# A change to a kernel

A Trainium2 kernel in raw Bass. Each change is traced through the code before it is run; then its result is given, and at the end why.

## The inputs

The reference program's inputs, by name, type and shape:

~~~text
L0_attn_x: float32 [16, 512, 128]
L0_attn_norm1_w: float32 [128]
L0_attn_in_proj_w: float32 [548, 128]
L0_attn_conv_w: float32 [288, 4]
L0_attn_conv_b: float32 [288]
L0_attn_A_log: float32 [4, 16]
L0_attn_dt_bias: float32 [4]
L0_attn_D: float32 [4]
L0_attn_out_proj_w: float32 [128, 256]
L0_attn_norm2_w: float32 [128]
L0_attn_gate_w: float32 [352, 128]
L0_attn_up_w: float32 [352, 128]
L0_attn_down_w: float32 [128, 352]
L0_ffn_weight_q: int8 [128, 128]
L0_ffn_weight_scale: float32 [128]
L0_ffn_bias: float32 [128]
~~~

## The kernel

This version passes the check below. Parts that the changes do not touch are left out, as marked.

~~~python
from contextlib import ExitStack
import numpy as np
import concourse.bass as bass
from concourse import mybir
ALU = mybir.AluOpType
ACT = mybir.ActivationFunctionType
AX = mybir.AxisListType
F32 = mybir.dt.float32
BF16 = mybir.dt.bfloat16
I8 = mybir.dt.int8
I32 = mybir.dt.int32
P = 128
NB, SEQ = 16, 512
BP = 2
PAIRS = NB // BP
T = BP * SEQ
NT = T // P
CB = SEQ // P
NH, DH, NS = 4, 64, 16
DI = NH * DH
NF = 352
FT = [128, 128, 96]
SUB = 32
NSUB = P // SUB
TAPS = 4
BCW = T // 4
ROUND = 1.5 * 2.0 ** 23
TWO_PI = 6.283185
BIG = 1e35
SEM_DMA = 16
C_CW, C_CB, C_BCW, C_BCB, C_D, C_DTB, C_ALOG, C_PHASE, C_N1, C_N2 = 0, 8, 10, 14, 15, 17, 18, 19, 20, 21
N_COLS = 22
R_ID, R_ONES, R_MASK, R_ALOG, R_WS, R_BIAS, R_SELB, R_SELC = 0, 1, 2, 3, 4, 5, 6, 10
N_ROWS = 14
def reused(engine, sem, n):
    if not (isinstance(n, int) and n == 0):
        engine.wait_ge(sem, n)
def build(nc, x, w_in, w_rep, w_gu, w_out, w_down, w_q, cols, rows, out):
    x_t = x.rearrange("b (c p) d -> (b c) p d", p=P)
    out_t = out.rearrange("b (c p) d -> (b c) p d", p=P)
    with ExitStack() as ctx:
        def sb(name, shape, dt=F32):
            return ctx.enter_context(nc.sbuf_tensor(name, shape, dt))
        def ps(name, shape, dt=F32):
            return ctx.enter_context(nc.psum_tensor(name, shape, dt))
        def sems(names):
            return [ctx.enter_context(nc.semaphore(n)) for n in names.split()]
        win = sb("win", [P, 2 * DI + 2 * NS])
        wrep = sb("wrep", [P, P])
        wgu = sb("wgu", [P, 2, NF])
# ... lines 51 to 61 left out
        tiny = sb("tiny", [P, 1])
# ... lines 63 to 68 left out
        xn = sb("xn", [P, 2, NT, P])
        xr = sb("xr", [P, NT, P])
        hn = sb("hn", [P, NT, P])
# ... lines 72 to 76 left out
        hst = sb("hst", [P, 2, NT])
# ... lines 78 to 88 left out
        lam = sb("lam", [P, T])
# ... lines 90 to 93 left out
        kf = sb("kf", [P, BP, SEQ])
# ... lines 95 to 103 left out
        hnT = sb("hnT", [P, T])
# ... lines 105 to 108 left out
        W0 = ps("W0", [P, T])
        W1 = ps("W1", [P, T])
        W2 = ps("W2", [P, T])
        X = ps("X", [P, 2, DI])
        Y = ps("Y", [P, SEQ])
# ... lines 114 to 138 left out
        ident = row[:, R_ID, :]
        loads = [(win, w_in), (wrep, w_rep), (wgu, w_gu), (wo, w_out), (wd, w_down), (wq8, w_q),
                 (col, cols), (row, rows)]
        ALL_CONST = SEM_DMA * len(loads)
        POOL_SET_FIRST = 6
        POOL_SET = POOL_SET_FIRST + NSUB - 1
        def c(k, n=1):
            return col[:, k:k + n]
        block = ctx.enter_context(nc.Block())
        def stages(engine, stage):
            stage(-1, 1)
            stage(0, 0)
            with engine.Fori(1, PAIRS - 4, 2) as k:
                stage(k, 1)
                stage(k + 1, 0)
            for k in range(PAIRS - 3, PAIRS):
                stage(k, k % 2)
        def has_cur(k):
            return not isinstance(k, int) or k >= 0
        def has_next(k):
            return not isinstance(k, int) or k + 1 < PAIRS
        def has_norm(k):
            return not isinstance(k, int) or k + 2 < PAIRS
        def has_load(k):
            return not isinstance(k, int) or k + 3 < PAIRS
        def chunks(a):
            return a.rearrange("p (c t) -> p c t", t=P) if len(a.shape) == 2 else a.rearrange("p b (c t) -> p (b c) t", t=P)
        @block.sync
        def _(sp_):
            def tokens(t, q, first=0, n=NT):
                return t[bass.ds(q * NT + first, n)].rearrange("c p d -> p c d")
# ... lines 170 to 172 left out
            def load_x(m):
                sp_.wait_ge(xn_ready, NT * m)
                sp_.dma_start(xa[:], tokens(x_t, m)).then_inc(xa_in, SEM_DMA)
            load_x(1)
            def stage(k, par):
                if has_cur(k):
                    reused(sp_, res_ready, 2 * k)
                    sp_.dma_start(xf[:], tokens(x_t, k)).then_inc(xf_in, SEM_DMA)
                if has_load(k):
                    load_x(k + 3)
                if has_cur(k):
                    for b in range(BP):
                        sp_.wait_ge(res_ready, 2 * k + b + 1)
                        sp_.dma_start(tokens(out_t, k, CB * b, CB), res[:, CB * b:CB * b + CB]).then_inc(out_done, SEM_DMA)
            stages(sp_, stage)
            sp_.wait_ge(out_done, SEM_DMA * BP * PAIRS)
        @block.gpsimd
        def _(pool):
            TT = nc.gpsimd.tensor_tensor
            nc.gpsimd.memset(mhalf[:], -0.5).then_inc(pool_set, 1)
            nc.gpsimd.memset(eps[:, 0, :], 1e-5).then_inc(pool_set, 1)
            nc.gpsimd.memset(eps[:, 1, :], 1e-6).then_inc(pool_set, 1)
            nc.gpsimd.memset(tiny[:], 1e-6).then_inc(pool_set, 1)
            nc.gpsimd.memset(quarter[:], TWO_PI / 4).then_inc(pool_set, 1)
            nc.gpsimd.memset(xrT[:], 0.0).then_inc(pool_set, 1)
            def norm_factors(m):
                pool.wait_ge(mean_var, NT * (m + 1))
                TT(st[:, 0, :], mv[:, :, 1], eps[:, 0, :], ALU.add).then_inc(rstd_t, 1)
                pool.wait_ge(rstd_t, m + 1)
                TT(st[:, 1, :], st[:, 0, :], mhalf[:], ALU.pow).then_inc(rstd, 1)
                pool.wait_ge(rstd, m + 1)
                TT(st[:, 2, :], st[:, 1, :], st[:, 1, :], ALU.mult).then_inc(r1_t, 1)
                pool.wait_ge(r1_t, 3 * m + 1)
                TT(st[:, 3, :], st[:, 2, :], mv[:, :, 1], ALU.mult).then_inc(r1_t, 1)
                pool.wait_ge(r1_t, 3 * m + 2)
                TT(st[:, 3, :], st[:, 3, :], eps[:, 1, :], ALU.add).then_inc(r1_t, 1)
                pool.wait_ge(r1_t, 3 * m + 3)
                TT(st[:, 4, :], st[:, 3, :], mhalf[:], ALU.pow).then_inc(r1, 1)
            pool.wait_ge(pool_set, 3)
            norm_factors(0)
            for i in range(1, NSUB):
                nc.gpsimd.memset(qc[:, :, i, 0:SUB * i], 0.0).then_inc(pool_set, 1)
            pool.wait_ge(pool_set, POOL_SET)
            def stage(k, par):
                n = k + 1
                if has_norm(k):
                    norm_factors(k + 2)
                if has_next(k):
                    pool.wait_ge(lam_ready, n + 1)
                    TT(lam[:], lam[:], dt[:], ALU.mult).then_inc(kw, 1)
                if has_next(k):
                    pool.wait_ge(big_ready, n + 1)
                    reused(pool, g_mm, 2 * NH * n)
                    sub = "p c (k t) -> p (c k) t"
                    bigs = big[:].rearrange(sub, t=SUB)
                    TT(kc[:].rearrange(sub, t=SUB), bigs,
                       bigs[:, :, SUB // 2 - 1:SUB // 2].broadcast_to([P, NT * NSUB, SUB]), ALU.subtract).then_inc(kc_diff, 1)
                    for i in range(NSUB):
                        s0 = SUB * i
                        piv = s0 + SUB // 2 - 1
                        TT(qc[:, :, i, s0:], big[:, :, piv:piv + 1].broadcast_to([P, NT, P - s0]), big[:, :, s0:],
                           ALU.subtract).then_inc(qc_diff, 1)
                    reused(pool, keT_mm, 2 * n)
                    TT(ke[:], big[:], big[:, :, P - 1:P].broadcast_to([P, NT, P]), ALU.subtract).then_inc(ke_diff, 1)
                if has_next(k):
                    pool.wait_ge(ke_exp, n + 1)
                    pool.wait_ge(kf_ready, n + 1)
                    TT(ke[:], ke[:], chunks(kf[:]), ALU.mult).then_inc(ke_ready, 1)
                    pool.wait_ge(q0_exp, n + 1)
                    pool.wait_ge(qf, n + 1)
                    TT(q0[:], q0[:], chunks(qs[:]), ALU.mult).then_inc(q0_ready, 1)
                if has_cur(k):
                    pool.wait_ge(g_scaled, NT * (k + 1))
                    TT(g[:], g[:], row[:, R_WS, :].unsqueeze(1).broadcast_to([P, NT, P]), ALU.mult).then_inc(g_wscaled, 1)
                    pool.wait_ge(g_wscaled, k + 1)
                    TT(g[:], g[:], row[:, R_BIAS, :].unsqueeze(1).broadcast_to([P, NT, P]), ALU.add).then_inc(g_bias, 1)
                    pool.wait_ge(g_ready, k + 1)
                    pool.wait_ge(xf_in, SEM_DMA * (k + 1))
                    reused(pool, out_done, SEM_DMA * BP * k)
                    for b in range(BP):
                        cc = slice(CB * b, CB * b + CB)
                        pool.wait_ge(s_ready, 2 * k + b + 1)
                        TT(g[:, cc], g[:, cc], h[:, cc], ALU.mult).then_inc(sg_done, 1)
                        pool.wait_ge(sg_done, 2 * k + b + 1)
                        TT(res[:, cc], g[:, cc], xf[:, cc], ALU.add).then_inc(res_ready, 1)
            stages(pool, stage)
        @block.tensor
        def _(pe):
            mm, transpose = nc.tensor.matmul, nc.tensor.transpose
            def project_sequence(W, w, par, b):
                return mm(W[:, SEQ * b:SEQ * b + SEQ], w, xrT[:, par, b, TAPS - 1:], start=True, stop=True)
            def project(W, w, par, sem):
                for b in range(BP):
                    i_ = project_sequence(W, w, par, b)
                i_.then_inc(sem, 1)
            def spread(W, sel, sem):
                for j in range(4):
                    i_ = mm(W[:, BCW * j:BCW * j + BCW], sel[:, j, :], bcn[:], start=True, stop=True)
                i_.then_inc(sem, 1)
            def u_to_tokens(half, n, par, W):
                for j in range(CB):
                    for c_ in range(2):
                        t0 = (half * CB + j) * P
                        i_ = transpose(W[:, DI * j + P * c_:DI * j + P * c_ + P], u[:, par, c_, t0:t0 + P], ident)
                i_.then_inc(uT_mm, 1)
            def keys_to_tokens(k, b):
                for j in range(CB):
                    i_ = transpose(Y[:, P * j:P * j + P], ke[:, CB * b + j, :], ident)
                i_.then_inc(keT_mm, 1)
            def scores(k, b):
                for hh in range(NH):
                    r = slice(32 * hh, 32 * hh + 32)
                    G = (W1, W2)[hh // 2][:, SEQ * (hh % 2):SEQ * (hh % 2) + SEQ]
                    for i in range(NSUB):
                        for j in range(CB):
                            i_ = mm(G[SUB * i:SUB * i + SUB, P * j:P * j + P], kc[r, CB * b + j, SUB * i:SUB * i + SUB],
                                    qc[r, CB * b + j, i, :], start=True, stop=True)
                    i_.then_inc(g_mm, 1)
            def state_terms(k, b, j):
                if j == 0:
                    pe.wait_ge(keT_ready, 2 * k + b + 1)
                    pe.wait_ge(uT_ready, 2 * k + 2)
                    reused(pe, state, 3 * (2 * k + b))
                if j == 2:
                    pe.wait_ge(state, 3 * (2 * k + b) + 2)
                for hh in range(NH):
                    i_ = mm(X[32 * hh:32 * hh + 32, j % 2, DH * hh:DH * hh + DH],
                            keT[:, j, 32 * hh:32 * hh + 32], uT[:, CB * b + j, DH * hh:DH * hh + DH],
                            start=True, stop=True)
                i_.then_inc(ku_mm, 1)
            def outputs_within(k, b, c_):
                if b:
                    pe.wait_ge(skip_added, 4 * k + c_ + 1)
                pe.wait_ge(gs_ready, NH * (2 * k + b) + 2 * c_ + 2)
                for e in range(2):
                    hh = 2 * c_ + e
                    for j in range(CB):
                        mm(W0[DH * e:DH * e + DH, SEQ * c_ + P * j:SEQ * c_ + P * j + P],
                           uT[:, CB * b + j, DH * hh:DH * hh + DH], gs[:, hh, P * j:P * j + P], start=(j == 0),
                           stop=(j == 0), skip_group_check=True)
            def outputs_from_state(k, b, c_):
                for j in range(1, CB):
                    if not c_:
                        pe.wait_ge(q0_ready, k + 1)
                        pe.wait_ge(state, 3 * (2 * k + b) + j)
                    i_ = mm(W0[:, SEQ * c_ + P * j:SEQ * c_ + P * j + P], sbd[:, j - 1, P * c_:P * c_ + P],
                            q0[:, CB * b + j, :], start=False, stop=True, skip_group_check=True)
                i_.then_inc(o_mm, 1)
            def output_projection(k, par, b):
                W = (Y, W0)[b]
                for j in range(CB):
                    for c_ in range(2):
                        i_ = mm(W[:, P * j:P * j + P], u[:, par, c_, SEQ * b + P * j:SEQ * b + P * j + P], wo[:, c_, :],
                                start=(c_ == 0), stop=(c_ == 1))
                i_.then_inc(out_mm, 1)
            def quantised_branch(k, par, b):
                if b == 0:
                    pe.wait_ge(h_ready, 2 * k + 1)
                else:
                    pe.wait_ge(g_scaled, NT * k + CB)
                for j in range(CB):
                    i_ = mm(Y[:, P * j:P * j + P], xqT[:, par, SEQ * b + P * j:SEQ * b + P * j + P], wq[:],
                            start=True, stop=True)
                i_.then_inc(gq_mm, 1)
            def gate_up(k, W, which, f):
                w = FT[f]
                for b in range(BP):
                    if which == 0 and f == 0:
                        pe.wait_ge(hnT_ready, 2 * k + b + 1)
                    i_ = mm(W[0:w, SEQ * b:SEQ * b + SEQ], wgu[:, which, P * f:P * f + w], hnT[:, SEQ * b:SEQ * b + SEQ],
                            start=True, stop=True)
                i_.then_inc(gu_mm, 1)
            pe.wait_ge(dve_set, 5)
            pe.wait_ge(act_set, 7)
            pe.wait_ge(pool_set, POOL_SET_FIRST)
            def stage(k, par):
                n, nxt = k + 1, 1 - par
                cur, has_n = has_cur(k), has_next(k)
                if has_n:
                    pe.wait_ge(xr_ready, n + 1)
                    reused(pe, dt_ready, n)
                    if cur:
                        reused(pe, s_ready, 2 * k)
                    for b in range(BP):
                        for j in range(CB * b, CB * b + CB):
                            i_ = transpose(W0[:, P * j:P * j + P], xr[:, j, :], ident)
                        i_.then_inc(xrT_mm, 1)
                if cur:
                    project_sequence(W1, win[:, P:DI], par, 1).then_inc(z_mm, 1)
                if has_n:
                    for j in range(4):
                        b, t0 = divmod(BCW * j, SEQ)
                        if t0 == 0:
                            pe.wait_ge(xrT_ready, 2 * n + b + 1)
# ... lines 367 to 373 left out
                    if cur:
                        pe.wait_ge(sz_ready, 2 * k + 2)
                    project_sequence(W0, wrep[:], nxt, 1).then_inc(dt_mm, 1)
                    if not cur:
                        project(W1, win[:, DI:DI + P], nxt, u_mm)
# ... lines 379 to 385 left out
                if has_n:
                    pe.wait_ge(bc_sq, n + 1)
                    mm(Y[:, 0:BCW], row[:, R_ONES, :], bcs[:], start=True, stop=True).then_inc(ss_mm, 1)
                if cur:
                    state_terms(k, 0, 0)
# ... lines 391 to 422 left out
                if has_n:
# ... lines 424 to 426 left out
                    else:
                        pe.wait_ge(u_conv, 6 * n + 3)
                    spread(W1, row[:, R_SELB:R_SELB + 4, :], rep_mm)
                    if not cur:
                        pe.wait_ge(u_conv, 6 * n + 6)
                    spread(W2, selc[:], rep_mm)
                if cur:
                    pe.wait_ge(yg_ready, 4 * k + 4)
                    output_projection(k, par, 1)
                if cur:
                    quantised_branch(k, par, 0)
                if cur and has_n:
                    pe.wait_ge(kb, n + 1)
                    project(W1, win[:, DI:DI + P], nxt, u_mm)
                    pe.wait_ge(qf, n + 1)
                    project(W2, win[:, DI + P:2 * DI], nxt, u_mm)
                if cur:
                    pe.wait_ge(h_ready, 2 * k + 2)
                    for b in range(BP):
                        pe.wait_ge(hn_ready, 2 * k + b + 1)
                        for j in range(CB * b, CB * b + CB):
                            i_ = transpose(W0[:, P * j:P * j + P], hn[:, j, :], ident)
                        i_.then_inc(hnT_mm, 1)
                    gate_up(k, W0, 0, 0)
                    if has_n:
                        pe.wait_ge(u_conv, 6 * n + 3)
                    gate_up(k, W1, 1, 0)
                    pe.wait_ge(gsilu, 3 * k + 1)
                    gate_up(k, W0, 1, 1)
                    quantised_branch(k, par, 1)
                    if has_n:
                        pe.wait_ge(u_conv, 6 * n + 6)
                    gate_up(k, W2, 0, 1)
                if has_n and not cur:
                    pe.wait_ge(qf, n + 1)
                    project(W2, win[:, 0:P], nxt, z_mm)
                if has_n:
                    pe.wait_ge(u_ready, 2 * n + 2)
                    if cur:
                        pe.wait_ge(ff_ready, 3 * k + 1)
                    else:
                        pe.wait_ge(kb, n + 1)
                    u_to_tokens(0, n, nxt, W1)
                if cur:
                    pe.wait_ge(gsilu, 3 * k + 2)
                    gate_up(k, W2, 0, 2)
                    pe.wait_ge(ff_ready, 3 * k + 2)
                    gate_up(k, W0, 1, 2)
                if has_n:
                    if cur:
                        pe.wait_ge(uT_ready, 2 * n + 1)
                    u_to_tokens(1, n, nxt, W1 if cur else W0)
                    if cur:
                        pe.wait_ge(gsilu, 3 * k + 3)
                        project(W2, win[:, 0:P], nxt, z_mm)
                    pe.wait_ge(ke_ready, n + 1)
                    if cur:
                        pe.wait_ge(g_scaled, NT * (k + 1))
                    else:
                        pe.wait_ge(xqT_ready, n + 1)
                    keys_to_tokens(n, 0)
                if cur:
                    pe.wait_ge(ff_ready, 3 * k + 3)
                    for b in range(BP):
                        for j in range(CB * b, CB * b + CB):
                            for f in range(3):
                                w = FT[f]
                                i_ = mm(W0[:, P * j:P * j + P], ff[0:w, f, P * j:P * j + P], wd[0:w, f, :],
                                        start=(f == 0), stop=(f == 2))
                        i_.then_inc(down_mm, 1)
                if has_n:
                    pe.wait_ge(uT_ready, 2 * n + 2)
                    project_sequence(W1, win[:, P:DI], nxt, 0)
            stages(pe, stage)
        @block.scalar
        def _(act):
            A = nc.scalar.activation
            act.wait_ge(const_in, ALL_CONST)
            act.preload_act_table_set("natural_log_exp_and_others")
            A(omega[:], c(C_ALOG), ACT.Exp, scale=0.5).then_inc(act_set, 1)
            A(row[:, R_ALOG, :], row[:, R_ALOG, :], ACT.Exp, scale=-0.5).then_inc(dve_set, 1)
            A(identb[:], ident, ACT.Copy).then_inc(act_set, 1)
            act.wait_ge(pool_set, POOL_SET_FIRST)
            act.wait_ge(act_set, 7)
            def evacuate_keys(k, b):
                act.wait_ge(keT_mm, 2 * k + b + 1)
                reused(act, ku_mm, 3 * (2 * k + b))
                A(keT[:], chunks(Y[:]), ACT.Copy).then_inc(keT_ready, 1)
            def evacuate_u(n, half, W):
                act.wait_ge(uT_mm, 2 * n + half + 1)
                A(uT[:, CB * half:CB * half + CB, :], W[:].rearrange("p (c d) -> p c d", d=DI), ACT.Copy).then_inc(uT_ready, 1)
            def squares(k, b):
                act.wait_ge(h_ready, 2 * k + b + 1)
                for j in range(CB * b, CB * b + CB):
                    A(hn[:, j, :], h[:, j, :], ACT.Square, accum_out=hst[:, 0, j:j + 1]).then_inc(h_sq, 1)
            def scale_quantised(k, par, b):
                act.wait_ge(gq_mm, 2 * k + b + 1)
                if b == 0:
                    reused(act, res_ready, 2 * k)
                for j in range(CB):
                    A(g[:, CB * b + j, :], Y[:, P * j:P * j + P], ACT.Copy,
                      scale=xscl[:, par, CB * b + j:CB * b + j + 1]).then_inc(g_scaled, 1)
            def last_tap(n, c_, par):
                act.wait_ge(u_mm, 2 * n + c_ + 1)
                A(u[:, par, c_, :], (W1, W2)[c_][:], ACT.Identity, bias=c(C_CB + c_),
                  scale=c(C_CW + TAPS * c_ + TAPS - 1)).then_inc(u_tap, 1)
            def stage(k, par):
                n, nxt = k + 1, 1 - par
                cur, has_n = has_cur(k), has_next(k)
                if not cur:
                    act.preload_act_table_set("silu_and_others")
                if has_n:
                    for b in range(BP):
                        act.wait_ge(xrT_mm, 2 * n + b + 1)
                        A(xrT[:, nxt, b, TAPS - 1:], W0[:, SEQ * b:SEQ * b + SEQ], ACT.Copy).then_inc(xrT_ready, 1)
                if cur:
                    act.wait_ge(z_mm, 2 * k + 2)
                    A(sz[:, 1, :], W1[:], ACT.Silu).then_inc(sz_ready, 1)
                if has_n:
                    act.wait_ge(bc_mm, n + 1)
                    reused(act, bcn_ready, n)
                    A(bc[:], Y[:, TAPS - 1:TAPS - 1 + BCW], ACT.Identity, bias=c(C_BCB), scale=c(C_BCW + TAPS - 1)).then_inc(bc_tap, 1)
                    act.wait_ge(bc_conv, 3 * n + 3)
                    A(bc[:], bc[:], ACT.Silu).then_inc(bc_silu, 1)
# ... lines 551 to 553 left out
                    act.wait_ge(sp_min, n + 1)
                    A(dt[:], dt[:], ACT.Exp).then_inc(sp_exp, 1)
                    act.wait_ge(sp_exp, n + 1)
                    A(dt[:], dt[:], ACT.Ln, bias=1.0).then_inc(sp_ln, 1)
                    if not cur:
                        last_tap(n, 0, nxt)
                    act.wait_ge(dt_ready, n + 1)
                    A(lg[:], dt[:], ACT.Square, scale=omega[:]).then_inc(x2, 1)
                    act.wait_ge(x2, n + 1)
                    A(lg[:], lg[:], ACT.Ln, bias=1.0).then_inc(lg_ready, 1)
                    act.wait_ge(lg_ready, n + 1)
                    A(sr[:], lg[:], ACT.Exp, scale=0.5).then_inc(sr_steps, 1)
                    A(lam[:], lg[:], ACT.Exp, scale=-0.5).then_inc(lam_ready, 1)
                    if not cur:
                        last_tap(n, 1, nxt)
                    act.wait_ge(sr_steps, 3 * n + 1)
                    A(sr[:], sr[:], ACT.Ln, bias=1.0).then_inc(sr_steps, 1)
                    act.wait_ge(sr_steps, 3 * n + 2)
                    A(sr[:], sr[:], ACT.Exp, scale=-1.0).then_inc(sr_steps, 1)
                    for i, (fn, arg) in enumerate(((ACT.Ln, {}), (ACT.Exp, {"scale": 0.5}), (ACT.Ln, {"bias": tiny[:]}),
                                                   (ACT.Exp, {"scale": -1.0}))):
# ... lines 575 to 582 left out
                    act.wait_ge(xqT_mm, n + 1)
                    A(xqT[:, nxt, :], Yb, ACT.Copy).then_inc(xqT_ready, 1)
                if cur:
                    evacuate_keys(k, 1)
                if not has_n:
                    act.preload_act_table_set("natural_log_exp_and_others")
                if has_n:
                    act.wait_ge(frac, n + 1)
                    A(qs[:], th[:, :, 1:], ACT.Sin, scale=TWO_PI).then_inc(qs_ready, 1)
                    A(rk[:], th[:], ACT.Abs).then_inc(fabs, 1)
                    act.wait_ge(fabs, n + 1)
                    A(kf[:], rk[:, :, 0:SEQ], ACT.Sin, scale=-TWO_PI, bias=quarter[:]).then_inc(ks_ready, 1)
                    act.preload_act_table_set("natural_log_exp_and_others")
                    act.wait_ge(kc_diff, n + 1)
                    A(kc[:], kc[:], ACT.Exp, scale=0.5).then_inc(kc_exp, 1)
                if cur:
                    squares(k, 0)
                if has_n:
                    for i in range(NSUB):
                        act.wait_ge(qc_diff, NSUB * n + i + 1)
                        A(qc[:, :, i, SUB * i:], qc[:, :, i, SUB * i:], ACT.Exp, scale=0.5).then_inc(qc_exp, 1)
                    act.wait_ge(ke_diff, n + 1)
                    A(ke[:], ke[:], ACT.Exp, scale=0.5).then_inc(ke_exp, 1)
                    reused(act, o_mm, 4 * n)
                    A(q0[:], big[:], ACT.Exp, scale=-0.5).then_inc(q0_exp, 1)
                    reused(act, state, 6 * n)
                    A(rho[:], big[:, :, P - 1], ACT.Exp, scale=-0.5).then_inc(rho_ready, 1)
                if cur:
                    squares(k, 1)
                    act.wait_ge(h_sq, NT * (k + 1))
                    A(hst[:, 1, :], hst[:, 0, :], ACT.Ln, scale=1.0 / P, bias=tiny[:]).then_inc(h_ln, 1)
                    act.wait_ge(h_ln, k + 1)
                    A(hst[:, 1, :], hst[:, 1, :], ACT.Exp, scale=-0.5).then_inc(h_rstd, 1)
                if cur and has_n:
                    reused(act, out_mm, 2 * k)
                    last_tap(n, 0, nxt)
                if cur:
                    for b in range(BP):
                        act.wait_ge(hnT_mm, 2 * k + b + 1)
                        A(hnT[:, SEQ * b:SEQ * b + SEQ], W0[:, SEQ * b:SEQ * b + SEQ], ACT.Copy).then_inc(hnT_ready, 1)
                if cur and has_n:
                    last_tap(n, 1, nxt)
                act.preload_act_table_set("silu_and_others")
                def gate(f):
                    w = FT[f]
                    act.wait_ge(gu_mm, 6 * k + (1, 4, 5)[f])
                    reused(act, ff_ready, 3 * k + f)
                    A(sg[0:w, :], (W0, W2, W2)[f][0:w, :], ACT.Silu).then_inc(gsilu, 1)
                def silu_u(c_):
                    act.wait_ge(u_conv, 6 * n + 3 * c_ + 3)
                    A(u[:, nxt, c_, :], u[:, nxt, c_, :], ACT.Silu).then_inc(u_ready, 1)
                if cur:
                    gate(0)
                if has_n:
                    silu_u(0)
                if cur:
                    scale_quantised(k, par, 0)
                if has_n:
                    silu_u(1)
                if cur:
                    scale_quantised(k, par, 1)
                if cur:
                    gate(1)
                if has_n:
                    evacuate_u(n, 0, W1)
                if cur:
                    gate(2)
                if has_n:
                    evacuate_u(n, 1, W1 if cur else W0)
                    act.wait_ge(z_mm, 2 * n + 1)
                    A(sz[:, 0, :], W2[:], ACT.Silu).then_inc(sz_ready, 1)
                    evacuate_keys(n, 0)
                if cur:
                    act.wait_ge(g_bias, k + 1)
                    A(g[:], g[:], ACT.Silu).then_inc(g_ready, 1)
            stages(act, stage)
        @block.vector
        def _(dve):
            V = nc.vector
            def token_stats(m):
                dve.wait_ge(xa_in, SEM_DMA * (m + 1))
                reused(dve, mean_var, NT * m)
                for j in range(NT):
                    V.bn_stats(bst[:, j, :], xa[:, j, :]).then_inc(stats, 1)
                reused(dve, r1, m)
                dve.wait_ge(stats, NT * (m + 1))
                V.memset(turn[:], 0.0)
                for j in range(NT):
                    V.bn_aggr(mv[:, j, :], bst[:, j, :]).then_inc(mean_var, 1)
            def normalise(m, par):
                dve.wait_ge(rstd, m + 1)
                for j in range(NT):
                    V.tensor_scalar(xn[:, par, j, :], xa[:, j, :], mv[:, j, 0:1], st[:, 1, j:j + 1], ALU.subtract,
                                    ALU.mult).then_inc(xn_ready, 1)
            def rms_normalise(m, par):
                dve.wait_ge(xn_ready, NT * (m + 1))
                dve.wait_ge(r1, m + 1)
                reused(dve, xrT_mm, 2 * m)
                V.tensor_tensor(xr[:], xn[:, par], st[:, 4, :].unsqueeze(2).broadcast_to([P, NT, P]), ALU.mult).then_inc(xr_ready, 1)
            def token_scales(m, par):
                V.tensor_reduce(st[:, 5, :], xn[:, par], AX.X, ALU.max, apply_absolute_value=True).then_inc(amax, 1)
                dve.wait_ge(amax, m + 1)
                V.tensor_scalar(xscl[:, par, :], st[:, 5, :], 1e-6, 1.0 / 127.0, ALU.max, ALU.mult).then_inc(xscale, 1)
                dve.wait_ge(xscale, m + 1)
                V.reciprocal(st[:, 7, :], xscl[:, par, :]).then_inc(rxs, 1)
            def quantise(m, par):
                dve.wait_ge(rxs, m + 1)
                V.tensor_tensor(hn[:], xn[:, par], st[:, 7, :].unsqueeze(2).broadcast_to([P, NT, P]), ALU.mult).then_inc(xs_t, 1)
            def round_quantised(m):
                dve.wait_ge(xs_t, m + 1)
                reused(dve, xqT_mm, m)
                V.tensor_scalar(xq[:], hn[:], ROUND, ROUND, ALU.add, ALU.subtract).then_inc(xq_ready, 1)
            def convolve(n, par, c_, W):
                dve.wait_ge(u_tap, 2 * n + c_ + 1)
                for i in range(TAPS - 1):
                    sh = TAPS - 1 - i
                    if i:
                        dve.wait_ge(u_conv, 6 * n + 3 * c_ + i)
                    uv = u[:, par, c_, :].rearrange("p (b t) -> p b t", b=BP)[:, :, sh:]
                    V.scalar_tensor_tensor(uv, W[:].rearrange("p (b t) -> p b t", b=BP)[:, :, 0:SEQ - sh],
                                           c(C_CW + TAPS * c_ + i), uv, ALU.mult, ALU.add).then_inc(u_conv, 1)
            mask = row[:, R_MASK, :].unsqueeze(1).broadcast_to([P, CB, P])
            def mask_scores(k, b, heads):
                if 0 in heads:
                    reused(dve, o_mm, 2 * (2 * k + b))
                for hh in heads:
                    dve.wait_ge(g_mm, NH * (2 * k + b) + hh + 1)
                    G = (W1, W2)[hh // 2][:, SEQ * (hh % 2):SEQ * (hh % 2) + SEQ]
                    V.tensor_tensor(chunks(gs[:, hh, :]), chunks(G), mask, ALU.mult).then_inc(gs_ready, 1)
            def advance_state(k, b, js):
                for j in js:
                    dve.wait_ge(ku_mm, 3 * (2 * k + b) + max(j + 1, 2))
                    if j == 0:
                        V.tensor_copy(sbd[:, 0, :], X[:, 0, :]).then_inc(state, 1)
                    else:
                        dve.wait_ge(state, 3 * (2 * k + b) + j)
                        dve.wait_ge(rho_ready, k + 1)
                        V.scalar_tensor_tensor(sbd[:, j, :], sbd[:, j - 1, :], rho[:, CB * b + j:CB * b + j + 1],
                                               X[:, j % 2, :], ALU.mult, ALU.add).then_inc(state, 1)
            def gate_outputs(k, par, b):
                for c_ in range(2):
                    dve.wait_ge(o_mm, 2 * (2 * k + b) + c_ + 1)
                    tt = slice(SEQ * b, SEQ * b + SEQ)
                    V.scalar_tensor_tensor(u[:, par, c_, tt], u[:, par, c_, tt], c(C_D + c_), W0[:, SEQ * c_:SEQ * c_ + SEQ],
                                           ALU.mult, ALU.add).then_inc(skip_added, 1)
                    if b == 0:
                        dve.wait_ge(sz_ready, 2 * k + c_ + 1)
                    dve.wait_ge(skip_added, 2 * (2 * k + b) + c_ + 1)
                    V.tensor_tensor(u[:, par, c_, tt], u[:, par, c_, tt], sz[:, c_, tt], ALU.mult).then_inc(yg_ready, 1)
            def add_mixer(k, par, b):
                cc = slice(CB * b, CB * b + CB)
                dve.wait_ge(out_mm, 2 * k + b + 1)
                if b == 0:
                    reused(dve, sg_done, 2 * k)
                V.tensor_tensor(h[:, cc], chunks((Y[:], W0[:, 0:SEQ])[b]), xn[:, par, cc], ALU.add).then_inc(h_ready, 1)
            def add_down(k, b):
                cc = slice(CB * b, CB * b + CB)
                dve.wait_ge(down_mm, 2 * k + b + 1)
                V.tensor_tensor(h[:, cc], chunks(W0[:])[:, cc], h[:, cc], ALU.add).then_inc(s_ready, 1)
            token_stats(0)
            V.memset(ones[:], 1.0).then_inc(act_set, 1)
            V.memset(reset[:], 1.0).then_inc(act_set, 1)
            V.memset(X[:], 0.0).then_inc(act_set, 1)
            normalise(0, 0)
            rms_normalise(0, 0)
            dve.wait_ge(const_in, ALL_CONST)
            V.tensor_scalar(win[:], win[:], c(C_N1), None, ALU.mult).then_inc(dve_set, 1)
            V.tensor_scalar(wrep[:], wrep[:], c(C_N1), None, ALU.mult).then_inc(dve_set, 1)
            V.tensor_scalar(wgu[:], wgu[:], c(C_N2), None, ALU.mult).then_inc(dve_set, 1)
            V.tensor_copy(wq[:], wq8[:].bitcast(I8)).then_inc(act_set, 1)
            dve.wait_ge(dve_set, 4)
            V.tensor_tensor(selc[:], row[:, R_SELC:R_SELC + 4, :], row[:, R_ALOG, :].unsqueeze(1).broadcast_to([P, 4, P]), ALU.mult).then_inc(dve_set, 1)
            dve.wait_ge(act_set, 6)
            V.memset(reset[:].rearrange("p (c t) -> p c t", t=P)[:, :, 0:1], 0.0).then_inc(act_set, 1)
            dve.wait_ge(act_set, 7)
            token_scales(0, 0)
            def stage(k, par):
# ... lines 760 to 762 left out
                def feed(f):
                    w = FT[f]
                    dve.wait_ge(gu_mm, 6 * k + (2, 3, 6)[f])
                    dve.wait_ge(gsilu, 3 * k + f + 1)
                    V.tensor_tensor(ff[0:w, f, :], sg[0:w, :], (W1, W0, W0)[f][0:w, :], ALU.mult).then_inc(ff_ready, 1)
                if cur and has_norm(k):
                    token_stats(k + 2)
                if has_n:
                    quantise(n, nxt)
                if has_n:
                    dve.wait_ge(bc_tap, n + 1)
                    for i in range(TAPS - 1):
                        if i:
                            dve.wait_ge(bc_conv, 3 * n + i)
                        V.scalar_tensor_tensor(bc[:], Y[:, i:i + BCW], c(C_BCW + i), bc[:], ALU.mult, ALU.add).then_inc(bc_conv, 1)
                    dve.wait_ge(dt_mm, n + 1)
                    reused(dve, kw, n)
                    V.tensor_scalar(dt[:], W0[:], c(C_DTB), 40.0, ALU.add, ALU.min).then_inc(sp_min, 1)
                if cur:
                    mask_scores(k, 0, (0, 1))
                if has_n:
                    round_quantised(n)
                    dve.wait_ge(sp_ln, n + 1)
                    V.scalar_tensor_tensor(dt[:], W0[:], c(C_DTB), dt[:], ALU.add, ALU.max).then_inc(dt_ready, 1)
                    dve.wait_ge(ss_mm, n + 1)
                    V.tensor_scalar(bcs[:], Y[:, 0:BCW], 1e-19, None, ALU.max).then_inc(ss_guard, 1)
# ... lines 789 to 795 left out
                if has_n:
                    dve.wait_ge(lg_ready, n + 1)
                    reused(dve, rho_ready, n)
                    V.tensor_tensor_scan(big[:].rearrange("p c t -> p (c t)"), reset[:], lg[:], 0.0, ALU.mult, ALU.add).then_inc(big_ready, 1)
                if cur:
                    gate_outputs(k, par, 0)
# ... lines 802 to 810 left out
                if has_n:
# ... lines 812 to 815 left out
                    for b in range(BP):
                        V.tensor_copy(th[:, b, 0:1], c(C_PHASE)).then_inc(th_ready, 1)
                        V.tensor_tensor_scan(th[:, b, 1:], ones[:], sr[:, SEQ * b:SEQ * b + SEQ], c(C_PHASE), ALU.mult,
                                             ALU.add).then_inc(th_ready, 1)
                    dve.wait_ge(th_ready, 4 * (n + 1))
                    reused(dve, ks_ready, n)
                    V.tensor_scalar(rk[:], th[:], ROUND, ROUND, ALU.add, ALU.subtract).then_inc(th_round, 1)
                    dve.wait_ge(th_round, n + 1)
                    V.tensor_tensor(th[:], th[:], rk[:], ALU.subtract).then_inc(frac, 1)
                if not cur:
                    convolve(n, nxt, 1, W2)
                if cur:
                    advance_state(k, 1, (0, 1))
                    advance_state(k, 1, (2,))
                    add_mixer(k, par, 0)
                    gate_outputs(k, par, 1)
                if has_n:
                    dve.wait_ge(kw, n + 1)
                    dve.wait_ge(rep_mm, 2 * n + 1)
                    V.tensor_tensor(lam[:], lam[:], W1[:], ALU.mult).then_inc(kb, 1)
                    dve.wait_ge(qs_ready, n + 1)
                    dve.wait_ge(rep_mm, 2 * n + 2)
                    V.tensor_tensor(qs[:].rearrange(flat), qs[:].rearrange(flat), W2[:], ALU.mult).then_inc(qf, 1)
                if cur:
                    add_mixer(k, par, 1)
                if has_n:
                    dve.wait_ge(kb, n + 1)
                    dve.wait_ge(ks_ready, n + 1)
                    V.tensor_tensor(kf[:].rearrange(flat), kf[:].rearrange(flat), lam[:], ALU.mult).then_inc(kf_ready, 1)
                if cur:
                    dve.wait_ge(h_rstd, k + 1)
                    for b in range(BP):
                        cc = slice(CB * b, CB * b + CB)
                        V.tensor_tensor(hn[:, cc], h[:, cc], hst[:, 1, cc].unsqueeze(2).broadcast_to([P, CB, P]),
                                        ALU.mult).then_inc(hn_ready, 1)
                if cur and has_n:
                    convolve(n, nxt, 0, W1)
                    convolve(n, nxt, 1, W2)
                if cur:
                    feed(0)
                if has_norm(k):
                    normalise(k + 2, par)
                if cur:
                    feed(1)
                if has_norm(k):
                    rms_normalise(k + 2, par)
                if cur:
                    feed(2)
                if has_n:
                    dve.wait_ge(kf_ready, n + 1)
                    dve.wait_ge(kc_exp, n + 1)
                    V.scalar_tensor_tensor(kc[:], kc[:], BIG, chunks(kf[:]), ALU.min, ALU.mult).then_inc(kc_ready, 1)
                    dve.wait_ge(qf, n + 1)
                    for i in range(NSUB):
                        s0 = SUB * i
                        dve.wait_ge(qc_exp, NSUB * n + i + 1)
                        i_ = V.scalar_tensor_tensor(qc[:, :, i, s0:], qc[:, :, i, s0:], BIG, chunks(qs[:])[:, :, s0:],
                                                    ALU.min, ALU.mult)
                    i_.then_inc(qc_ready, 1)
# ... lines 875 to 881 left out
def kernel(**inputs):
# ... lines 883 to 902 left out
    cols[:, C_BCW:C_BCW + TAPS] = np.tile(cw[DI:], (4, 1))
    cols[:, C_BCB] = np.tile(cb[DI:], 4)
# ... lines 905 to 926 left out
    aps = [nc.dram_tensor(f"in_{k}", a.shape, mybir.dt.from_np(a.dtype), kind="ExternalInput").ap()
           for k, a in arrays.items()]
    out = nc.dram_tensor("out", v["a_x"].shape, F32, kind="ExternalOutput").ap()
# ... lines 930 to 933 left out
~~~

## The check

Each version is built for the chip and then run in the instruction-level simulator with its race detector on. The run must end, and the outputs must be finite and agree with the reference within bounds. A version can fail by a data race, a semaphore race, a deadlock, NaN or inf, wrong values, a read of memory that it has not written, or a refusal by the build. The simulator fills memory that was never written with NaN and refuses most reads of bytes that still belong to an earlier tile. The race detector takes semaphore waits and drains, with what follows from them, as order. Queue order serves between TensorE's matmuls and transposes, except in the row-tile case below; on another engine it does not order a compute instruction's write after an earlier compute instruction's read, whatever the distance. It also counts as data races, when nothing orders them, two engines on one PSUM bank and 32-partition quadrant, reads included; two matmuls from different row tiles of one tiling mode into one bank and quadrant; and two Pool instructions in which different Q7 cores both read or both write the same 16 partitions, the cores being counted from each operand's start partition. A wait on an engine's compute instruction covers its earlier compute instructions. Most reads of SBUF or PSUM bytes last written under another tensor's name are refused, padding included.

## Change 1, to the kernel above

~~~diff
--- before.py
+++ after.py
@@ -235,6 +235,9 @@
                     reused(pool, keT_mm, 2 * n)
                     TT(ke[:], big[:], big[:, :, P - 1:P].broadcast_to([P, NT, P]), ALU.subtract).then_inc(ke_diff, 1)
                 if has_next(k):
+                    pool.wait_ge(kb, n + 1)
+                    pool.wait_ge(ks_ready, n + 1)
+                    TT(chunks(kf[:]), chunks(kf[:]), chunks(lam[:]), ALU.mult).then_inc(kf_ready, 1)
                     pool.wait_ge(ke_exp, n + 1)
                     pool.wait_ge(kf_ready, n + 1)
                     TT(ke[:], ke[:], chunks(kf[:]), ALU.mult).then_inc(ke_ready, 1)
@@ -319,7 +322,7 @@
                             q0[:, CB * b + j, :], start=False, stop=True, skip_group_check=True)
                 i_.then_inc(o_mm, 1)
             def output_projection(k, par, b):
-                W = (Y, W0)[b]
+                W = (Y[:], W0[:, SEQ:])[b]
                 for j in range(CB):
                     for c_ in range(2):
                         i_ = mm(W[:, P * j:P * j + P], u[:, par, c_, SEQ * b + P * j:SEQ * b + P * j + P], wo[:, c_, :],
@@ -334,14 +337,19 @@
                     i_ = mm(Y[:, P * j:P * j + P], xqT[:, par, SEQ * b + P * j:SEQ * b + P * j + P], wq[:],
                             start=True, stop=True)
                 i_.then_inc(gq_mm, 1)
-            def gate_up(k, W, which, f):
+            def gate_up_sequence(W, which, f, b):
                 w = FT[f]
+                return mm(W[0:w, SEQ * b:SEQ * b + SEQ], wgu[:, which, P * f:P * f + w], hnT[:, SEQ * b:SEQ * b + SEQ],
+                          start=True, stop=True)
+            def gate_up(W, which, f):
                 for b in range(BP):
-                    if which == 0 and f == 0:
-                        pe.wait_ge(hnT_ready, 2 * k + b + 1)
-                    i_ = mm(W[0:w, SEQ * b:SEQ * b + SEQ], wgu[:, which, P * f:P * f + w], hnT[:, SEQ * b:SEQ * b + SEQ],
-                            start=True, stop=True)
+                    i_ = gate_up_sequence(W, which, f, b)
                 i_.then_inc(gu_mm, 1)
+            def h_to_features(k, b):
+                pe.wait_ge(hn_ready, 2 * k + b + 1)
+                for j in range(CB * b, CB * b + CB):
+                    i_ = transpose(W0[:, P * j:P * j + P], hn[:, j, :], ident)
+                i_.then_inc(hnT_mm, 1)
             pe.wait_ge(dve_set, 5)
             pe.wait_ge(act_set, 7)
             pe.wait_ge(pool_set, POOL_SET_FIRST)
@@ -438,25 +446,27 @@
                 if cur and has_n:
                     pe.wait_ge(kb, n + 1)
                     project(W1, win[:, DI:DI + P], nxt, u_mm)
+                if cur:
+                    h_to_features(k, 0)
+                if cur and has_n:
                     pe.wait_ge(qf, n + 1)
                     project(W2, win[:, DI + P:2 * DI], nxt, u_mm)
                 if cur:
+                    pe.wait_ge(hnT_ready, 2 * k + 1)
+                    gate_up_sequence(W0, 0, 0, 0)
                     pe.wait_ge(h_ready, 2 * k + 2)
-                    for b in range(BP):
-                        pe.wait_ge(hn_ready, 2 * k + b + 1)
-                        for j in range(CB * b, CB * b + CB):
-                            i_ = transpose(W0[:, P * j:P * j + P], hn[:, j, :], ident)
-                        i_.then_inc(hnT_mm, 1)
-                    gate_up(k, W0, 0, 0)
+                    h_to_features(k, 1)
+                    pe.wait_ge(hnT_ready, 2 * k + 2)
+                    gate_up_sequence(W0, 0, 0, 1).then_inc(gu_mm, 1)
                     if has_n:
                         pe.wait_ge(u_conv, 6 * n + 3)
-                    gate_up(k, W1, 1, 0)
+                    gate_up(W1, 1, 0)
                     pe.wait_ge(gsilu, 3 * k + 1)
-                    gate_up(k, W0, 1, 1)
+                    gate_up(W0, 1, 1)
                     quantised_branch(k, par, 1)
                     if has_n:
                         pe.wait_ge(u_conv, 6 * n + 6)
-                    gate_up(k, W2, 0, 1)
+                    gate_up(W2, 0, 1)
                 if has_n and not cur:
                     pe.wait_ge(qf, n + 1)
                     project(W2, win[:, 0:P], nxt, z_mm)
@@ -469,9 +479,9 @@
                     u_to_tokens(0, n, nxt, W1)
                 if cur:
                     pe.wait_ge(gsilu, 3 * k + 2)
-                    gate_up(k, W2, 0, 2)
+                    gate_up(W2, 0, 2)
                     pe.wait_ge(ff_ready, 3 * k + 2)
-                    gate_up(k, W0, 1, 2)
+                    gate_up(W0, 1, 2)
                 if has_n:
                     if cur:
                         pe.wait_ge(uT_ready, 2 * n + 1)
@@ -515,10 +525,15 @@
             def evacuate_u(n, half, W):
                 act.wait_ge(uT_mm, 2 * n + half + 1)
                 A(uT[:, CB * half:CB * half + CB, :], W[:].rearrange("p (c d) -> p c d", d=DI), ACT.Copy).then_inc(uT_ready, 1)
-            def squares(k, b):
+            def norm_of_h(k, b):
                 act.wait_ge(h_ready, 2 * k + b + 1)
+                cc = slice(CB * b, CB * b + CB)
                 for j in range(CB * b, CB * b + CB):
                     A(hn[:, j, :], h[:, j, :], ACT.Square, accum_out=hst[:, 0, j:j + 1]).then_inc(h_sq, 1)
+                act.wait_ge(h_sq, NT * k + CB * (b + 1))
+                A(hst[:, 1, cc], hst[:, 0, cc], ACT.Ln, scale=1.0 / P, bias=tiny[:]).then_inc(h_ln, 1)
+                act.wait_ge(h_ln, 2 * k + b + 1)
+                A(hst[:, 1, cc], hst[:, 1, cc], ACT.Exp, scale=-0.5).then_inc(h_rstd, 1)
             def scale_quantised(k, par, b):
                 act.wait_ge(gq_mm, 2 * k + b + 1)
                 if b == 0:
@@ -596,7 +611,7 @@
                     act.wait_ge(kc_diff, n + 1)
                     A(kc[:], kc[:], ACT.Exp, scale=0.5).then_inc(kc_exp, 1)
                 if cur:
-                    squares(k, 0)
+                    norm_of_h(k, 0)
                 if has_n:
                     for i in range(NSUB):
                         act.wait_ge(qc_diff, NSUB * n + i + 1)
@@ -608,11 +623,7 @@
                     reused(act, state, 6 * n)
                     A(rho[:], big[:, :, P - 1], ACT.Exp, scale=-0.5).then_inc(rho_ready, 1)
                 if cur:
-                    squares(k, 1)
-                    act.wait_ge(h_sq, NT * (k + 1))
-                    A(hst[:, 1, :], hst[:, 0, :], ACT.Ln, scale=1.0 / P, bias=tiny[:]).then_inc(h_ln, 1)
-                    act.wait_ge(h_ln, k + 1)
-                    A(hst[:, 1, :], hst[:, 1, :], ACT.Exp, scale=-0.5).then_inc(h_rstd, 1)
+                    norm_of_h(k, 1)
                 if cur and has_n:
                     reused(act, out_mm, 2 * k)
                     last_tap(n, 0, nxt)
@@ -640,9 +651,8 @@
                 if has_n:
                     silu_u(1)
                 if cur:
+                    gate(1)
                     scale_quantised(k, par, 1)
-                if cur:
-                    gate(1)
                 if has_n:
                     evacuate_u(n, 0, W1)
                 if cur:
@@ -692,9 +702,10 @@
                 dve.wait_ge(xs_t, m + 1)
                 reused(dve, xqT_mm, m)
                 V.tensor_scalar(xq[:], hn[:], ROUND, ROUND, ALU.add, ALU.subtract).then_inc(xq_ready, 1)
-            def convolve(n, par, c_, W):
-                dve.wait_ge(u_tap, 2 * n + c_ + 1)
-                for i in range(TAPS - 1):
+            def convolve(n, par, c_, W, taps=range(TAPS - 1)):
+                for i in taps:
+                    if i == 0:
+                        dve.wait_ge(u_tap, 2 * n + c_ + 1)
                     sh = TAPS - 1 - i
                     if i:
                         dve.wait_ge(u_conv, 6 * n + 3 * c_ + i)
@@ -735,6 +746,11 @@
                 if b == 0:
                     reused(dve, sg_done, 2 * k)
                 V.tensor_tensor(h[:, cc], chunks((Y[:], W0[:, 0:SEQ])[b]), xn[:, par, cc], ALU.add).then_inc(h_ready, 1)
+            def normalise_h(k, b):
+                cc = slice(CB * b, CB * b + CB)
+                dve.wait_ge(h_rstd, 2 * k + b + 1)
+                V.tensor_tensor(hn[:, cc], h[:, cc], hst[:, 1, cc].unsqueeze(2).broadcast_to([P, CB, P]),
+                                ALU.mult).then_inc(hn_ready, 1)
             def add_down(k, b):
                 cc = slice(CB * b, CB * b + CB)
                 dve.wait_ge(down_mm, 2 * k + b + 1)
@@ -837,19 +853,14 @@
                     dve.wait_ge(rep_mm, 2 * n + 2)
                     V.tensor_tensor(qs[:].rearrange(flat), qs[:].rearrange(flat), W2[:], ALU.mult).then_inc(qf, 1)
                 if cur:
+                    normalise_h(k, 0)
                     add_mixer(k, par, 1)
-                if has_n:
-                    dve.wait_ge(kb, n + 1)
-                    dve.wait_ge(ks_ready, n + 1)
-                    V.tensor_tensor(kf[:].rearrange(flat), kf[:].rearrange(flat), lam[:], ALU.mult).then_inc(kf_ready, 1)
-                if cur:
-                    dve.wait_ge(h_rstd, k + 1)
-                    for b in range(BP):
-                        cc = slice(CB * b, CB * b + CB)
-                        V.tensor_tensor(hn[:, cc], h[:, cc], hst[:, 1, cc].unsqueeze(2).broadcast_to([P, CB, P]),
-                                        ALU.mult).then_inc(hn_ready, 1)
                 if cur and has_n:
-                    convolve(n, nxt, 0, W1)
+                    convolve(n, nxt, 0, W1, (0,))
+                if cur:
+                    normalise_h(k, 1)
+                if cur and has_n:
+                    convolve(n, nxt, 0, W1, (1, 2))
                     convolve(n, nxt, 1, W2)
                 if cur:
                     feed(0)
~~~

### Trace

1. Hunks, in order.
 - Pool `stage`: new waits `kb`, `ks_ready` and a multiply `kf *= lam`, incrementing `kf_ready`.
 - PE `output_projection`: b=1 target moves to `W0[:, SEQ:]` (second bank of W0).
 - PE helpers: `gate_up_sequence`, `gate_up` without the inner `hnT_ready` wait, `h_to_features`.
 - PE `stage`: `h_to_features(k, 0)` now precedes the W2 projection; gate-up 0 is issued per sequence; two later calls lose an argument.
 - ACT: `norm_of_h` per half; `h_ln` and `h_rstd` now count 2 per stage; `gate(1)` precedes `scale_quantised(k, par, 1)`.
 - DVE: `convolve` takes taps; `normalise_h` is new; the kf multiply is removed; `normalise_h(k, 0)` comes before `add_mixer(k, par, 1)`.

2. Pool kf multiply. Are the operands legal? kf, lam and the output are SBUF fp32, all [128, 8, 128] after `chunks`: kf goes through `p b (c t) -> p (b c) t`, lam through `p (c t)`. No PSUM is touched, so the Trainium skill's GPSIMD page (no PSUM access) is respected. The removed DVE block carried `kb` and `ks_ready` at n+1; both moved with it. ACT writes kf before `ks_ready`; DVE writes lam before `kb`. Stage -1 (n=0): both waits are for 1, then `kf_ready`=1. Pool waits for `kf_ready` 1 before `ke[:] * kf`, which also handles the same-engine dependency. All operands start at partition 0, so each core stays on its own 16 partitions.

3. Can ACT overwrite lam in the next stage while Pool still reads it? ACT's lam write follows `dt_ready` n+1 from DVE. DVE passed `kf_ready` for the earlier pair before its kc product, ahead of that `dt_ready`. So the Pool read is finished. The kf rewrite by ACT follows `frac`, later still on DVE, and for the ke read it follows `evacuate_keys`, whose `keT_mm` comes after PE's `ke_ready`. Both are ordered.

4. Could the new Pool waits deadlock? `kb` needs `kw`, which is earlier on Pool, and `rep_mm`, whose `spread(W1, ...)` does not wait for `ke_ready` in printed lines. Pool waited for `kf_ready` at the same place previously, which itself required `kb`. No new cycle appears.

5. Output projection, b=1, stage k=0. The writer is now `W = (Y[:], W0[:, SEQ:])[b]`, columns 512 to 1023, bank 1 of W0. `pe.wait_ge(yg_ready, 4 * k + 4)` asks for 4; DVE's four gated products are by then complete, so its reads of both W0 banks in `gate_outputs(k, par, 1)` are over. The write itself is ordered.

6. Who reads the projection? `add_mixer` is not changed by the diff: `chunks((Y[:], W0[:, 0:SEQ])[b])`. For b=1 it reads columns 0 to 511. In stage 0 those were last written by `outputs_within`/`outputs_from_state` for b=1, c_=0: the mixer output of channels 0 to 127, not the projected tokens. The bytes are written and finite, but the values are wrong. h for sequence 1 of every pair would be wrong, and so would the output.

7. Does anything else write bank 0 of W0 near that read? `h_to_features(k, 0)` transposes chunks j=0..3 into `W0[:, 0:512]`. Its waits for k=0: `hn_ready` 1, and before it on the queue `kb` 2 (n=1). The increment of `hn_ready` to 1 comes from `normalise_h(0, 0)`, which sits directly before `add_mixer(k, par, 1)` on DVE. Thus the PE is released by an instruction earlier than the read.

8. Is there another edge from the DVE read to the PE transposes? The read increments `h_ready` to 2. PE's `pe.wait_ge(h_ready, 2 * k + 2)` now stands after `h_to_features(k, 0)` and after `gate_up_sequence(W0, 0, 0, 0)`, so it covers neither. In the other direction, the DVE read waits for `out_mm` 2, which is incremented before the transposes; it does not wait for `hnT_mm`. ACT's `norm_of_h(k, 1)` waits for `h_ready` 2 and precedes the copy into hnT, so `hnT_ready` 1 does order `gate_up_sequence` after the read, but the transposes themselves precede that chain. The write by PE and the read by DVE are unordered, in the same bytes, bank and all four quadrants.

9. With bank 1 as reader, the early transposes would have touched a different bank; the move in `output_projection` fits that purpose, but the reader stayed behind. Both engines become ready at about the same moment: DVE starts the add after `hn_ready` 1, and PE starts the transposes. The Trainium skill's PSUM page says such a pair on one bank and quadrant raises a collision. It repeats for every k from 0 to 7, since both are under `if cur`.

10. Remaining PE and ACT order. `hnT_mm` 2k+1 and 2k+2 are met by the two `h_to_features`; `hnT_ready` is waited for before each sequence of gate-up 0. Gate-up counts stay: W0 f0 gives 6k+1, W1 gives 6k+2, W0 f1 gives 6k+3, W2 gives 6k+4, then 6k+5 and 6k+6. `gate(1)` waits for 6k+4; PE reaches it after `quantised_branch(k, par, 1)`, which needs only `g_scaled` NT*k+4 from the first half. Moving `gate(1)` ahead of the second scaling closes no cycle.

11. Norm counts. `h_sq` waits are 8k+4 and 8k+8; `h_ln` 2k+1, 2k+2; `h_rstd` likewise on DVE. hst columns per half are distinct. All agree.

12. Taps: `convolve(n, nxt, 0, W1, (0,))` waits for `u_tap` 2n+1, then taps 1 and 2 wait for `u_conv` 6n+1 and 6n+2. ACT issues `last_tap(n, 0, nxt)` after `norm_of_h(k, 1)`, which needs only `add_mixer` 1, already before the convolution. No deadlock.

13. Stage -1 has no `cur`, so neither fault arises there. Stage 0 should meet the unordered pair first: PE transposes into `W0[:, 0:512]` against DVE's `add_mixer(0, 0, 1)` read. It holds on any schedule, as no wait connects the two. The wrong half read in step 6 is equally certain but would show only when outputs are compared. The forecast is a data race report on W0 in stage 0.

Verdict before the run: it fails with a data race (chance of passing: 2 in 100).

### Result

The version failed with a data race.

~~~text
PsumBankConflict: PSUM bank conflict (core 0): PE WRITE(W0) and the earlier DVE READ(W0) both use PSUM bank 0, partitions 0-31, and nothing orders them: the earlier instruction is DVE instruction #160 and engine PE is only synchronized with DVE instructions through #159.
Prior Instruction I-4197 : DVE TensorTensor wait:S[out_mm]>=2 out=[dt.float32@h_set+512:[[1024, 128], [1, 512]]] in=[dt.float32@W0_set:[[1024, 128], [1, 512]], dt.float32@xn_set+512:[[2048, 128], [1, 512]]] op=AluOpType.add  update:S[h_ready]++1
Current Instruction I-897 :  PE Matmult wait:S[hn_ready]>=1 out=[dt.float32@W0_set:[[1024, 128], [1, 128]]] in=[dt.float32@row_set:[[1792, 128], [1, 128]], dt.float32@hn_set:[[1024, 128], [1, 128]]] start_tensor_calc=True stop_tensor_calc=True is_transpose=True tile_size=(128, 128) tile_position=(0, 0) 
~~~

## Trying a fix

Steps 6 to 8 found this fault. DVE #160, waiting on `out_mm` 2 and updating `h_ready`, is `add_mixer(0, 0, 1)`; PE's transpose I-897, waiting on `hn_ready` 1, is only covered through #159, `normalise_h(0, 0)`. The stale `W0[:, 0:SEQ]` reader must move to bank 1.

~~~diff
--- before.py
+++ after.py
@@ -746,5 +746,5 @@
                 if b == 0:
                     reused(dve, sg_done, 2 * k)
-                V.tensor_tensor(h[:, cc], chunks((Y[:], W0[:, 0:SEQ])[b]), xn[:, par, cc], ALU.add).then_inc(h_ready, 1)
+                V.tensor_tensor(h[:, cc], chunks((Y[:], W0[:, SEQ:])[b]), xn[:, par, cc], ALU.add).then_inc(h_ready, 1)
             def normalise_h(k, b):
                 cc = slice(CB * b, CB * b + CB)
~~~

The add now reads columns 512 to 1023, where the projection wrote them, while the early transposes and the first gate-up sequence stay in bank 0. PE writes bank 1 again only after `h_ready` 2k+2. This also mends the wrong values. No count or space changes. The remaining risk is a hidden fault in the moved kf multiply, the split norm counts or an order that rests on left-out lines; the printed waits appear to cover these. Chance of passing: 92 in 100.

The patched version passed the check.

The pass confirms that reading `W0[:, SEQ:]` removes the conflict and gives outputs within bounds; it was not run on a chip. The patch cures the fault: the add takes the half that holds the projection, with no added wait. It gives up nothing of the change, and the early transposes stay. No other printed reader needs mending. The moved kf multiply and the split norm passed only together with the rest, so neither is proven alone.

## Why change 1 failed

The rule that decides the case is in the check and in the Trainium skill's PSUM page: two engines on one bank and quadrant need an order, reads included. In the kernel before the change, `pe.wait_ge(h_ready, 2 * k + 2)` stood before all the hn transposes and protected the read.

A chip would be harmed (not run): the wrong half is read under any timing, and an overlap would raise `PSUM_COLLISION`, with mostly wrong data for a colliding reader.

The trace in hindsight. The forecast was right. Steps 7 and 8 decided it, and the message bears them out. Step 6 found the second fault, the wrong half, which no run showed alone; the patched version mends both with one line. What columns 0 to 511 held rests partly on the left-out calls of `outputs_within` and `outputs_from_state`; that it was not the projection follows from printed lines. The pass agrees, for the simulator, with the closures in steps 2 to 4 and 10 to 12. Step 4's first argument has only the printed part of PE's stage to lean on; its second needs no left-out line, since Pool's old wait for `kf_ready` already required both `kb` and `ks_ready`. Step 1 undercounts: five `gate_up` calls lose an argument, not two; nothing rests on it.

To carry over. When a matmul result moves to another PSUM bank so that a later write can start earlier, check that every reader moved with it, and that some chain of waits orders the early write after another engine's last read of the bank and quadrants it overwrites.
